# Second PSUM bank for the input transposes, with reordered weight preparation, round-1 tail and attention-weight cuts

A Trainium2 kernel in raw Bass, reviewed for correctness before it was run.

## The reference

~~~python
import numpy as np
import jax
import jax.numpy as jnp
def _softmax(x, axis=-1):
    return jax.nn.softmax(x, axis=axis)
def _gelu(x):
    return jax.nn.gelu(x, approximate=True)
def _silu(x):
    return jax.nn.silu(x)
def _sigmoid(x):
    return jax.nn.sigmoid(x)
def _layernorm(x, axis=-1, eps=1e-05):
    m = jnp.mean(x, axis=axis, keepdims=True)
    v = jnp.var(x, axis=axis, keepdims=True)
    return (x - m) / jnp.sqrt(v + eps)
def _scatter_add(tgt, idx, src, axis=0):
    return tgt.at[idx].add(src)
def _segment_sum(src, seg, n):
    return jax.ops.segment_sum(src, seg, n)
kernel_name = 'mk_macaron_d1_jaxref_r4_87b581'
def setup_inputs(seed: int=0):
    np.random.seed(seed)
    _w = jnp.asarray
    def _L0_attn_setup():
        import jax, jax.numpy as jnp
        import numpy as np
        EPS = 1e-15
        HEAD_DIM = 32
        PAD_VAL = 1.0
        key = jax.random.key(seed)
        k1, k2, k3, k4 = jax.random.split(key, 4)
        B, N, C = (2, 1024, 512)
        s = 1.0 / np.sqrt(C).astype(np.float32)
        x = jax.random.normal(k1, (B, N, C), jnp.float32)
        w_qkv = jax.random.normal(k2, (3 * C, C), jnp.float32) * s
        w_proj = jax.random.normal(k3, (C, C), jnp.float32) * s
        b_proj = jax.random.normal(k4, (C,), jnp.float32) * 0.01
        return {'x': x, 'w_qkv': w_qkv, 'w_proj': w_proj, 'b_proj': b_proj}
    _L0_attn_in = _L0_attn_setup()
    def _L0_ffn_setup():
        import jax, jax.numpy as jnp
        import numpy as np
        GROUP_SIZE = 64
        def ternary_quant(w_fp32, g=GROUP_SIZE):
            w = w_fp32.astype(jnp.bfloat16)
            w_g = w.reshape(-1, g)
            scale = jnp.clip(jnp.mean(jnp.abs(w_g), axis=-1, keepdims=True), 1e-08, None)
            q = jnp.clip(jnp.round(w_g / scale), -1, 1)
            w_hat = (q * scale).reshape(w.shape)
            return w + jax.lax.stop_gradient(w_hat - w)
        def rms_norm(x):
            eps = jnp.finfo(x.dtype).eps.astype(jnp.float32)
            xf = x.astype(jnp.float32)
            inv = jax.lax.rsqrt(jnp.mean(xf * xf, axis=-1, keepdims=True) + eps)
            return (xf * inv).astype(x.dtype)
        key = jax.random.key(seed)
        k1, k2, k3 = jax.random.split(key, 3)
        B, S, D = (2, 512, 512)
        H = 4 * D
        x = jax.random.normal(k1, (B, S, D), dtype=jnp.float32).astype(jnp.bfloat16)
        w_gate_up = jax.random.normal(k2, (2 * H, D), dtype=jnp.float32) * 0.02
        w_proj = jax.random.normal(k3, (D, H), dtype=jnp.float32) * 0.02
        return {'x': x, 'w_gate_up': w_gate_up, 'w_proj': w_proj}
    _L0_ffn_in = _L0_ffn_setup()
    _d = {'L0_attn_x': _L0_attn_in['x'], 'L0_attn_w_qkv': _L0_attn_in['w_qkv'], 'L0_attn_w_proj': _L0_attn_in['w_proj'], 'L0_attn_b_proj': _L0_attn_in['b_proj'], 'L0_ffn_w_gate_up': _L0_ffn_in['w_gate_up'], 'L0_ffn_w_proj': _L0_ffn_in['w_proj']}
    _x0 = _d['L0_attn_x']
    _d['L0_attn_x'] = jax.random.normal(jax.random.fold_in(jax.random.key(seed), 1), (4, 512, 512), dtype=_x0.dtype)
    del _x0
    return _d
def reference(L0_attn_x, L0_attn_w_qkv, L0_attn_w_proj, L0_attn_b_proj, L0_ffn_w_gate_up, L0_ffn_w_proj):
    def _L0_attn_ref(x, w_qkv, w_proj, b_proj):
        import jax, jax.numpy as jnp
        import numpy as np
        EPS = 1e-15
        HEAD_DIM = 32
        PAD_VAL = 1.0
        B, N, C = x.shape
        d = HEAD_DIM
        h = C // d
        qkv = (x @ w_qkv.T).reshape(B, N, 3, C)
        q, k, v = (qkv[:, :, 0], qkv[:, :, 1], qkv[:, :, 2])
        def to_heads(t):
            return t.reshape(B, N, h, d).transpose(0, 2, 3, 1)
        q = jax.nn.relu(to_heads(q))
        k = jax.nn.relu(to_heads(k))
        v = to_heads(v)
        v_pad = jnp.pad(v, ((0, 0), (0, 0), (0, 1), (0, 0)), constant_values=PAD_VAL)
        vk = jnp.einsum('bhen,bhdn->bhed', v_pad, k)
        out = jnp.einsum('bhed,bhdn->bhen', vk, q)
        out = out[:, :, :-1] / (out[:, :, -1:] + EPS)
        out = out.reshape(B, C, N).transpose(0, 2, 1)
        return out @ w_proj.T + b_proj
    def _L0_ffn_ref(x, w_gate_up, w_proj):
        import jax, jax.numpy as jnp
        import numpy as np
        GROUP_SIZE = 64
        def ternary_quant(w_fp32, g=GROUP_SIZE):
            w = w_fp32.astype(jnp.bfloat16)
            w_g = w.reshape(-1, g)
            scale = jnp.clip(jnp.mean(jnp.abs(w_g), axis=-1, keepdims=True), 1e-08, None)
            q = jnp.clip(jnp.round(w_g / scale), -1, 1)
            w_hat = (q * scale).reshape(w.shape)
            return w + jax.lax.stop_gradient(w_hat - w)
        def rms_norm(x):
            eps = jnp.finfo(x.dtype).eps.astype(jnp.float32)
            xf = x.astype(jnp.float32)
            inv = jax.lax.rsqrt(jnp.mean(xf * xf, axis=-1, keepdims=True) + eps)
            return (xf * inv).astype(x.dtype)
        wq_gu = ternary_quant(w_gate_up)
        gu = jnp.einsum('bsd,hd->bsh', x, wq_gu)
        gate, up = jnp.split(gu, 2, axis=-1)
        h = jax.nn.silu(gate) * up
        hn = rms_norm(h)
        wq_p = ternary_quant(w_proj)
        return jnp.einsum('bsh,dh->bsd', hn, wq_p)
    x = L0_attn_x
    x = x + 0.5 * _L0_ffn_ref(_layernorm(x, axis=-1), L0_ffn_w_gate_up, L0_ffn_w_proj)
    x = x + _L0_attn_ref(_layernorm(x, axis=-1), L0_attn_w_qkv, L0_attn_w_proj, L0_attn_b_proj)
    x = x + 0.5 * _L0_ffn_ref(_layernorm(x, axis=-1), L0_ffn_w_gate_up, L0_ffn_w_proj)
    return x
_drawn_inputs = setup_inputs
def setup_inputs(seed=0):
    import zlib
    import numpy as np
    out = dict(_drawn_inputs(seed))
    spreads = {}
    factors = {'L0_attn_b_proj': 6.522}
    for name, (base, spread) in spreads.items():
        noise = np.random.default_rng([zlib.crc32(name.encode()), seed]).standard_normal(out[name].shape)
        drawn = base * np.exp(spread * noise) if base else spread * noise
        out[name] = jnp.asarray(drawn.astype(out[name].dtype))
    for name, factor in factors.items():
        out[name] = (out[name] * factor).astype(out[name].dtype)
    return out
~~~

## The kernel before

This version passed the check below.

Parts that the change does not touch are left out, as marked.

~~~python
from contextlib import ExitStack
import concourse.bass as bass
from concourse import mybir
F32, F16, BF16 = mybir.dt.float32, mybir.dt.float16, mybir.dt.bfloat16
U16, U32 = mybir.dt.uint16, mybir.dt.uint32
ALU, ACT, AX = mybir.AluOpType, mybir.ActivationFunctionType, mybir.AxisListType
P = 128
BLOCKS, TOK, D = 4, 512, 512
HID = 2048
TILES = TOK // P
DC = D // P
HC = HID // P
GROUP = 64
PIECE = 1024
GU_PIECES, PIECES = 16, 24
GPP = PIECE // GROUP
UNITS = 16
HEAD = 32
HPG = P // HEAD
KV_W = P + HPG
ROUNDS = 12
XN, HN = 2.0 ** 11, 2.0 ** 10
GU_OUT = 2.0 / XN
FFN_OUT = 0.5 * 2.0 / HN
WA, QK = 2.0 ** 12, 2.0 ** 8
QKV_OUT = QK / (XN * WA)
CREDIT = 2
# ... lines 28 to 44 left out
KV_USE, TILE_USE = proj_orders()
# ... lines 46 to 53 left out
def macaron_kernel(nc, x_in, w_qkv, w_proj, b_proj, w_gate_up, w_down, out):
    ctx = ExitStack()
    def sb(name, shape, dt):
        return ctx.enter_context(nc.sbuf_tensor(name, shape, dt))
    def pb(name, shape, dt):
        return ctx.enter_context(nc.psum_tensor(name, shape, dt))
    def sem(name):
        return ctx.enter_context(nc.semaphore(name))
    with ctx:
# ... lines 63 to 116 left out
        w_bf = [region(att_w, 4096 + 1024 * i, 1024, BF16) for i in range(2)]
        w_thr = [region(att_w, 6144 + 1024 * i, 1024, BF16) for i in range(2)]
        w_abs = region(att_w, 8192, 1024, BF16)
        w_sign = region(att_w, 9216, 1024, BF16)
        w_half = [region(att_w, 10240 + 1024 * i, 1024, BF16) for i in range(2)]
        w_hat = [region(att_w, 12288 + 1024 * i, 1024, BF16) for i in range(2)]
        w_q = [region(att_w, 14336 + 1024 * i, 1024, BF16) for i in range(2)]
        gate_ps = pb("gate_ps", [P, 2, TOK], F32)
        up_ps = pb("up_ps", [P, 2, TOK], F32)
        proj_ps = pb("proj_ps", [P, 2, D], F32)
        t_ps = pb("t_ps", [P, 2 * DC, P], F16)
        aux_ps = pb("aux_ps", [P, TOK], F32)
        x_here = [sem(f"x_here{b}") for b in range(BLOCKS)]
        bias_here = sem("bias_here")
        raw_here = [sem(f"raw_here{i}") for i in range(2)]
        aw_here = [sem(f"aw_here{i}") for i in range(2)]
        out_stored = sem("out_stored")
        zeroed = sem("zeroed")
        consts = sem("consts")
        wb_done = sem("wb_done")
        half_done = sem("half_done")
        asum_done = sem("asum_done")
        mean_done = sem("mean_done")
        sign_done = sem("sign_done")
        over_done = sem("over_done")
# ... lines 142 to 248 left out
        def _(pool):
# ... lines 250 to 276 left out
            def difference(p, i):
                pool.wait_ge(what_done, p + 1)
                pool.wait_ge(half_done, p + 1)
                nc.gpsimd.tensor_tensor(w_hat[i], w_hat[i], w_half[i], ALU.subtract).then_inc(wr_done, 1)
            def final_weights(p, i, read):
                pool.wait_ge(wr_done, p + 1)
                if type(read) is not int or read > 0:
                    pool.wait_ge(wt_done, read)
                nc.gpsimd.tensor_tensor(w_q[i], w_half[i], w_hat[i], ALU.add).then_inc(wq_done, 1)
            rstd(0)
            clear_acc(0)
# ... lines 288 to 298 left out
            for n in range(1, ROUNDS):
# ... lines 300 to 314 left out
                if n < ROUNDS - 2:
                    rstd(n + 2)
            pool.wait_ge(inv_ready, ffn_no(ROUNDS - 1) + 1)
            for j in range(2, HC, 3):
                nc.gpsimd.tensor_tensor(hbuf[:, j, :], hbuf[:, j, :], inv_b[:, :], ALU.mult).then_inc(pool_normed, 1)
        @block.scalar
        def _(act):
            act.sem_inc(gate_used, CREDIT)
            act.sem_inc(abs_done, 1)
            act.sem_inc(aw_placed, 1)
            def no_register_wait():
                act.sem_inc(act_passed, 1)
            def x_high(i, t):
                act.wait_ge(lnx_done, i + 1)
                no_register_wait()
                nc.scalar.activation(xn[:, 0, bass.ds(t * D, D)], lnx[:, :], ACT.Copy).then_inc(xhi_done, 1)
            def place_xT(i, t):
                act.wait_ge(tT_done, i + 1)
                nc.scalar.activation(xT[:, :, t * P:(t + 1) * P], t_ps[:, :, :], ACT.Copy).then_inc(xT_done, 1)
            def silu_gate(i, s):
                act.wait_ge(gate_done, i + 1)
                act.wait_ge(up_used, i + 1)
                nc.scalar.activation(silu[:, s, :], gate_ps[:, s, :], ACT.Silu, scale=GU_OUT).then_inc(gate_used, 1)
            def square(i, c, j):
                act.wait_ge(up_used, i + 1 + CREDIT)
                act.wait_ge(acc_done, c + 1)
                no_register_wait()
                nc.scalar.activation(sq[:, :], hbuf[:, j, :] if type(j) is int else
                                     hbuf[:, :, :].rearrange("p j n -> p (j n)")[:, bass.ds(j * TOK, TOK)],
                                     ACT.Square).then_inc(sq_done, 1)
            hflat = hbuf[:, :, :].rearrange("p j n -> p (j n)")
# ... lines 346 to 350 left out
            def spread_inverse(n):
                act.wait_ge(bc_done, ffn_no(n) + 1)
                nc.scalar.activation(inv_b[:, :], aux_ps[:, :], ACT.Copy).then_inc(inv_ready, 1)
            def to_bf16(i, here, dve_read):
                act.wait_ge(raw_here[i], here)
                if type(dve_read) is not int or dve_read > 0:
                    act.wait_ge(what_done, dve_read)
                nc.scalar.activation(w_bf[i], w_raw[i], ACT.Copy).then_inc(wb_done, 1)
            def halve(i):
                nc.scalar.activation(w_half[i], w_raw[i], ACT.Copy, scale=0.5).then_inc(half_done, 1)
            def spread_scales(p, i):
                act.wait_ge(hs_done, p + 1)
                nc.scalar.activation(w_thr[i].rearrange("p (g e) -> p g e", e=GROUP),
                                     hs[:, i, :].rearrange("p (g o) -> p g o", o=1)
                                     .broadcast_to([P, GPP, GROUP]), ACT.Copy).then_inc(thr_done, 1)
            def place_gate_up(p):
                act.wait_ge(wt_done, p + 1)
                nc.scalar.activation(gu_w[:, :, :].rearrange("p k (s f) -> p s k f", s=2)[:, :, :, p * P:(p + 1) * P],
                                     proj_ps[:, p % 2, :].bitcast(BF16).rearrange("p (s k m) -> p s k m", s=2, k=DC),
                                     ACT.Copy).then_inc(w_placed, 1)
            def place_down(i, d):
                act.wait_ge(wt_done, d * 2 + (GU_PIECES + i + 1))
                no_register_wait()
                nc.scalar.activation(down_w[:, 8 * i:8 * i + 8, bass.ds(d * P, P)],
                                     proj_ps[:, i, :].bitcast(BF16).rearrange("p (j m) -> p j m", j=8), ACT.Copy)\
                  .then_inc(w_placed, 1)
            to_bf16(0, 16, 0)
            halve(0)
            spread_scales(0, 0)
            for t in range(TILES):
                act.wait_ge(lnx_done, t + 1)
                nc.scalar.activation(xn[:, 0, t * D:(t + 1) * D], (lnx, inv_b)[t % 2][:, :], ACT.Copy)\
                  .then_inc(xhi_done, 1)
            for t in range(TILES):
                place_xT(t, t)
            for it in range(GU_PIECES + 4):
                if it < GU_PIECES:
                    if it:
                        spread_scales(it, it % 2)
                    q = it + 1
                    to_bf16(q % 2, 16 * (q // 2 + 1), q - 1)
                if it in LN1_AT:
                    x_high(TILES + LN1_AT.index(it), LN1_AT.index(it))
                if 3 <= it < GU_PIECES + 3:
                    silu_gate(it - 3, (it - 3) % 2)
                if 2 <= it < GU_PIECES + 2:
                    place_gate_up(it - 2)
                if it >= 4:
                    square(it - 4, it - 4, it - 4)
                if it < GU_PIECES:
                    if q % 2 == 0:
                        act.wait_ge(wq_done, q // 2)
                    elif q > 1:
                        act.wait_ge(wq_odd_done, (q - 1) // 2)
                    halve(q % 2)
            for t in range(TILES):
                place_xT(TILES + t, t)
            spread_inverse(0)
            def cut_high(w, k, here):
                act.wait_ge(aw_here[k], here)
                no_register_wait()
                nc.scalar.activation(aw_cut[k][:, 0, :], aw_raw[:, k, :], ACT.Copy,
                                     scale=r_unit[:, bass.ds(w, 1)]).then_inc(awhi_done, 1)
            def place_unit(w, k):
                act.wait_ge(awt_done, w + 1)
                no_register_wait()
                nc.scalar.activation(
                    att_w[:, :].rearrange("p (a u m) -> p a (u m)", a=2 * DC, u=UNITS)[:, :, bass.ds(w * P, P)],
                    aux_ps[:, :].bitcast(F16).rearrange("p (a m) -> p a m", a=2 * DC) if k == 0 else t_ps[:, :, :],
                    ACT.Copy).then_inc(aw_placed, 1)
            def place_oT(n, t):
                act.wait_ge(oT_done, TILES * (n - 4) + t + 1)
# ... lines 423 to 425 left out
            def output_high(n, t):
                act.wait_ge(up_used, pair_base(n) + 6 + t + 1 + CREDIT)
                nc.scalar.activation(on[:, 0, t * D:(t + 1) * D], o_buf[t % 2][:, :], ACT.Copy).then_inc(ohi_done, 1)
            def ffn_turn(n, t):
                f, pb0, norm = ffn_no(n), pair_base(n), is_ffn(n - 1)
                for i in range(2):
# ... lines 432 to 451 left out
                    for s in range(2):
                        j = 2 * i + s
                        square(t * 4 + (pb0 + j), t * 4 + (HC * f + j), t * 4 + j)
                        if n == 2:
# ... lines 456 to 458 left out
                            nc.scalar.activation(aw_hl[:, 1, :], aw_raw[:, s, :], ACT.Abs,
                                                 accum_out=rowsum[:, bass.ds(t * 4 + j, 1)]).then_inc(abs_done, 1)
                    if n == 1:
                        if not last:
                            if first:
                                act.wait_ge(wq_odd_done, GU_PIECES // 2)
                            else:
                                act.wait_ge(wq_done, t * 2 + (GU_PIECES // 2 + i))
                            halve(q)
                        if not first:
                            place_down(1 - i, t if i else t - 1)
            for n in range(1, ROUNDS):
# ... lines 471 to 485 left out
                else:
                    a = n - 4
                    for u in range(6):
                        if norm:
                            for c in (2 * u, 2 * u + 1):
                                h_high(HC * 3 + c, c, hn)
                            act.wait_ge(lo_done, HC * 3 + 2 * u + 1)
                        act.wait_ge(gate_done, pb0 + u + 1)
                        nc.scalar.activation(hbuf[:, 2 * u, :], gate_ps[:, u % 2, :],
# ... lines 495 to 503 left out
                if n == ROUNDS - 1:
                    spread_inverse(n)
                    for j in range(HC):
                        if j % 3 == 2:
                            act.wait_ge(pool_normed, j // 3 + 1)
                        else:
                            act.wait_ge(normed, HC * 7 + j + 1 - (j + 1) // 3)
                        nc.scalar.activation(last_hn4[:, 0, j, :], hbuf[:, j, :], ACT.Copy).then_inc(hi_done, 1)
                else:
                    for t in range(TILES):
                        if n == 8:
                            place_oT(7, t)
                        place_xT(TILES * (n + 1) + t, t)
                        if n == 1 and t == 0:
                            place_down(1, TILES - 1)
                        if t == 2 and is_ffn(n) and n != 8:
                            spread_inverse(n)
                    if n == 8:
                        spread_inverse(n)
                if not is_ffn(n):
                    for t in range(TILES):
                        i = pb0 + 6 + t
                        act.wait_ge(gate_done, i + 1)
                        if a == 0:
                            act.wait_ge(lo_done, HC * 4)
                        else:
                            act.wait_ge(olo_done, TILES * a)
                        nc.scalar.activation(hbuf[:, 12 + t, 0:2 * KV_W], gate_ps[:, i % 2, 0:2 * KV_W], ACT.Copy)\
                          .then_inc(gate_used, 1)
                        if t:
# ... lines 534 to 536 left out
        def _(dve):
# ... lines 538 to 563 left out
            def ln_apply(n, t):
                if n or t:
                    dve.wait_ge(xn_done, t + TILES * n)
                nc.vector.tensor_scalar(lnx[:, :], x_tile(n % 4, t), mv[:, bass.ds(t * 2, 1)], rs[:, bass.ds(t, 1)],
                                        ALU.subtract, ALU.mult).then_inc(lnx_done, 1)
            def x_low(n, t):
                dve.wait_ge(xhi_done, t + (TILES * n + 1))
                nc.vector.tensor_tensor(xn[:, 1, bass.ds(t * D, D)], lnx[:, :], xn[:, 0, bass.ds(t * D, D)],
                                        ALU.subtract).then_inc(xn_done, 1)
            def hidden(i, j, s, lows=0):
                if type(lows) is not int or lows:
# ... lines 575 to 586 left out
            def mean_squares(n):
                f = ffn_no(n)
                dve.wait_ge(ss_done, f + 1)
                nc.vector.tensor_scalar(ms[:, :], aux_ps[:, 0:TILES], HN ** -2.0 / HID, 1.1920929e-07 * HN ** -2.0,
                                        ALU.mult, ALU.add).then_inc(ms_done, 1)
                dve.wait_ge(inv_done, f + 1)
                for t in range(TILES):
# ... lines 594 to 596 left out
            def output_tile(n, t):
# ... lines 598 to 600 left out
                if is_ffn(n):
                    nc.vector.scalar_tensor_tensor(out=tile, in0=proj_ps[:, use % 2, :], scalar=FFN_OUT, in1=tile,
                                                   op0=ALU.mult, op1=ALU.add).then_inc(proj_used, 1)
                else:
                    nc.vector.scalar_tensor_tensor(out=tile, in0=proj_ps[:, use % 2, :], scalar=y_scale[:, 0:1],
                                                   in1=tile, op0=ALU.mult, op1=ALU.add).then_inc(proj_used, 1)
                    dve.wait_ge(proj_used, use + 1 + CREDIT)
                    nc.vector.tensor_tensor(tile, tile, bias[:, :], ALU.add).then_inc(xb_done, 1)
            def group_scales(p, i, read):
                dve.wait_ge(wb_done, p + 1)
                nc.vector.tensor_reduce(out=asum[:, :], in_=w_bf[i].rearrange("p (g e) -> p g e", e=GROUP),
                                        axis=AX.X, op=ALU.add, apply_absolute_value=True).then_inc(asum_done, 1)
                if type(read) is not int or read > 0:
                    dve.wait_ge(what_done, read)
                dve.wait_ge(asum_done, p + 1)
                nc.vector.tensor_scalar(sbf[:, :], asum[:, :], 1.0 / GROUP, None, ALU.mult).then_inc(mean_done, 1)
                nc.vector.tensor_scalar(w_abs.bitcast(U16), w_bf[i].bitcast(U16), 0x7FFF, None, ALU.bitwise_and)
                dve.wait_ge(mean_done, p + 1)
                nc.vector.tensor_scalar(hs[:, i, :], sbf[:, :], 1e-8, 0.5, ALU.max, ALU.mult).then_inc(hs_done, 1)
                nc.vector.tensor_scalar(w_sign.bitcast(U16), w_bf[i].bitcast(U16), 0x8000, None,
                                        ALU.bitwise_and).then_inc(sign_done, 1)
            def ternary(p, i, free_sem, free):
# ... lines 623 to 625 left out
                dve.wait_ge(over_done, p + 1)
                nc.vector.tensor_tensor(w_abs, w_abs, w_thr[i], ALU.mult).then_inc(size_done, 1)
                dve.wait_ge(size_done, p + 1)
                if type(free) is not int or free > 0:
                    dve.wait_ge(free_sem, free)
                nc.vector.tensor_tensor(w_hat[i].bitcast(U16), w_abs.bitcast(U16), w_sign.bitcast(U16),
                                        ALU.bitwise_or).then_inc(what_done, 1)
            def odd_final_weights(p):
                dve.wait_ge(wr_done, p + 1)
                if p > 1:
                    dve.wait_ge(wt_done, p - 1)
                nc.vector.tensor_tensor(w_q[1], w_half[1], w_hat[1], ALU.add).then_inc(wq_odd_done, 1)
            group_scales(0, 0, 0)
            for t in range(TILES):
                ln_stats(0, t)
            ternary(0, 0, wq_done, 0)
            dve.wait_ge(rs_done, 1)
            for t in range(TILES + 1):
                if t < TILES:
                    if t >= 2:
                        dve.wait_ge(xn_done, t - 1)
                    nc.vector.tensor_scalar((lnx, inv_b)[t % 2][:, :], x_tile(0, t), mv[:, 2 * t:2 * t + 1],
                                            rs[:, t:t + 1], ALU.subtract, ALU.mult).then_inc(lnx_done, 1)
                if t:
                    dve.wait_ge(xhi_done, t)
                    nc.vector.tensor_tensor(xn[:, 1, (t - 1) * D:t * D], (lnx, inv_b)[(t - 1) % 2][:, :],
                                            xn[:, 0, (t - 1) * D:t * D], ALU.subtract).then_inc(xn_done, 1)
            for it in range(GU_PIECES + 3):
                if 1 <= it < GU_PIECES:
                    ternary(it, it % 2, wq_odd_done if it % 2 else wq_done, (it - 1) // 2 if it % 2 else it // 2)
                if it in LN1_AT:
                    dve.wait_ge(rs_done, 2)
                    ln_apply(1, LN1_AT.index(it))
                if it + 1 < GU_PIECES:
                    group_scales(it + 1, (it + 1) % 2, it + 1)
                if it in LN1_AT:
                    x_low(1, LN1_AT.index(it))
                if it % 2 == 0 and 2 <= it <= GU_PIECES:
                    odd_final_weights(it - 1)
                if it == 3:
                    for t in range(TILES):
                        ln_stats(1, t)
                if it >= 3:
                    hidden(it - 3, it - 3, (it - 3) % 2)
            mean_squares(0)
            for t in range(TILES):
# ... lines 672 to 677 left out
            def attention_scales():
# ... lines 679 to 688 left out
                nc.vector.tensor_scalar(y_scale[:, :], gexp[:, 0:1], gexp[:, 1:2], 0.25 / (QK * WA),
                                        ALU.mult, ALU.mult).then_inc(scales_done, 1)
                dve.wait_ge(scales_done, 1)
            def ffn_turn(n, t):
                pb0, norm = pair_base(n), is_ffn(n - 1)
                for i in range(2):
# ... lines 695 to 705 left out
                    for s in range(2):
                        j = 2 * i + s
                        if norm:
                            h_low(t * 4 + (HC * ffn_no(n - 1) + j), t * 4 + j, hn)
                        hidden(t * 4 + (pb0 + j), t * 4 + j, s,
                               t * 4 + (HC * ffn_no(n - 1) + j + 1) if norm else 0)
                        if n == 1 and s == 0:
                            if type(t) is int and i == 1:
                                ternary(p, i, wq_odd_done, GU_PIECES // 2)
                            else:
                                ternary(p, i, wq_done, t * 2 + (GU_PIECES // 2 + i - 1) if type(t) is not int
                                        else GU_PIECES // 2)
                    if n == 3:
                        for k in range(2):
                            w = t * 4 + (2 * i + k)
                            dve.wait_ge(awhi_done, w + 1)
                            nc.vector.scalar_tensor_tensor(out=aw_cut[k][:, 1, :], in0=aw_raw[:, k, :],
                                                           scalar=r_unit[:, bass.ds(w, 1)], in1=aw_cut[k][:, 0, :],
                                                           op0=ALU.mult, op1=ALU.subtract).then_inc(awlo_done, 1)
            def output_low(a, t):
                dve.wait_ge(ohi_done, TILES * a + t + 1)
                nc.vector.tensor_tensor(on[:, 1, t * D:(t + 1) * D], o_buf[t % 2][:, :], on[:, 0, t * D:(t + 1) * D],
                                        ALU.subtract).then_inc(olo_done, 1)
            for n in range(1, ROUNDS):
                f, pb0 = ffn_no(n), pair_base(n)
                norm = is_ffn(n - 1)
                if n < ROUNDS - 1:
                    dve.wait_ge(rs_done, n + 2)
                if norm:
                    dve.wait_ge(inv_ready, ffn_no(n - 1) + 1)
                if n == 3:
# ... lines 737 to 744 left out
                else:
                    a = n - 4
                    for u in range(6):
# ... lines 748 to 754 left out
                        if norm:
                            dve.wait_ge(lo_done, HC * 3 + 2 * u + 2)
                        dve.wait_ge(up_done, pb0 + u + 1)
                        if u in (2, 3):
                            nc.vector.tensor_scalar(hbuf[:, 2 * u + 1, :], up_ps[:, u % 2, :], QKV_OUT, None,
                                                    ALU.mult).then_inc(up_used, 1)
                        else:
                            nc.vector.tensor_scalar(hbuf[:, 2 * u + 1, :], up_ps[:, u % 2, :], QKV_OUT, 0.0,
                                                    ALU.mult, ALU.max).then_inc(up_used, 1)
                        if u < TILES:
                            x_low(n + 1, u)
# ... lines 766 to 771 left out
                    nc.vector.tensor_tensor(kv_rhs[:, :, 0:P],
                                            proj_ps[:, use % 2, :].rearrange("p (g m) -> p g m", g=DC),
                                            mask[:, :].rearrange("p (o m) -> p o m", o=1).broadcast_to([P, DC, P]),
                                            ALU.mult).then_inc(proj_used, 1)
                    dve.wait_ge(proj_done, use + 2)
                    for g in range(DC):
# ... lines 778 to 823 left out
                            last = nc.vector.tensor_tensor(
                                o_buf[t % 2][:, 256 * s:256 * s + 256].rearrange("p (g h e) -> p g h e", g=2, h=HPG),
                                halves[s][:, :, 0:P].rearrange("p g (h e) -> p g h e", h=HPG),
                                den[:, 8 * s:8 * s + 8].rearrange("p (g h o) -> p g h o", g=2, o=1)
                                .broadcast_to([P, 2, HPG, HEAD]), ALU.mult)
                        last.then_inc(up_used, 1)
                        if t:
                            output_low(a, t - 1)
                    output_low(a, TILES - 1)
        @block.tensor
        def _(pe):
            pe.wait_ge(consts, 5)
            def transpose_x(i, t):
                pe.wait_ge(xn_done, i + 1)
                if i >= 1:
                    pe.wait_ge(xT_done, i)
                for r in range(2):
                    for k in range(DC):
                        mm = nc.tensor.transpose(t_ps[:, r * DC + k, :], xn[:, r, t * D + k * P:t * D + (k + 1) * P],
                                                 ident16[:, :])
                mm.then_inc(tT_done, 1)
            def gate_up(i, j, s):
                for ps, done, used, first in ((gate_ps, gate_done, gate_used, 0), (up_ps, up_done, up_used, HID)):
                    pe.wait_ge(used, i + 1)
                    for k in range(DC):
                        for r in range(2):
                            mm = nc.tensor.matmul(ps[:, s, :], gu_w[:, k, bass.ds(j * P + first, P)],
                                                  xT[:, r * DC + k, :], start=(k + r == 0),
                                                  stop=(k == DC - 1 and r == 1))
                    mm.then_inc(done, 1)
            def sum_squares(n):
                f = ffn_no(n)
# ... lines 856 to 858 left out
                for t in range(TILES):
                    mm = nc.tensor.matmul(aux_ps[:, t:t + 1], acc[:, t * P:(t + 1) * P], ones[:, 0:1],
                                          start=True, stop=True)
                mm.then_inc(ss_done, 1)
            def spread_inverse(n):
                pe.wait_ge(diag_done, ffn_no(n) + 1)
                nc.tensor.matmul(aux_ps[:, :], ones[:, :], diag[:, :], start=True, stop=True).then_inc(bc_done, 1)
            def project(n, t, between=None):
                use = TILE_USE[n] + t
# ... lines 868 to 875 left out
                for m, (lhs, rhs) in enumerate(terms):
                    if n == ROUNDS - 1 and t == 0 and m % 2 == 0:
                        pe.wait_ge(lo_done, HC * 7 + m // 2 + 1)
                    mm = nc.tensor.matmul(proj_ps[:, use % 2, :], lhs, rhs, start=(m == 0), stop=(m == len(terms) - 1))
                    if between is not None and m == between[0]:
                        between[1](n + 1)
                mm.then_inc(proj_done, 1)
            def transpose_weights(i, ready_sem, ready, placed):
                pe.wait_ge(ready_sem, ready)
                if type(placed) is not int or placed > 0:
                    pe.wait_ge(w_placed, placed)
                for m in range(8):
                    mm = nc.tensor.transpose(proj_ps[:, i, :].bitcast(BF16)[:, m * P:(m + 1) * P],
                                             w_q[i][:, m * P:(m + 1) * P], identb[:, :])
                mm.then_inc(wt_done, 1)
            def transpose_units(t, i):
                pe.wait_ge(awlo_done, t * 4 + 2 * i)
                pe.wait_ge(aw_placed, t * 4 + (2 * i - 1))
                for k in range(2):
                    for m in range(2 * DC):
                        dst = aux_ps[:, :].bitcast(F16)[:, m * P:(m + 1) * P] if k == 0 else t_ps[:, m, :]
                        mm = nc.tensor.transpose(dst, aw_cut[k][:, m // DC, (m % DC) * P:(m % DC + 1) * P],
                                                 ident16[:, :])
                    mm.then_inc(awt_done, 1)
            def transpose_output(n, t):
                done = TILES * (n - 4) + t
# ... lines 902 to 906 left out
                for m in range(2 * DC):
                    c = t * D + (m % DC) * P
                    mm = nc.tensor.transpose(aux_ps[:, :].bitcast(F16)[:, m * P:(m + 1) * P], on[:, m // DC, c:c + P],
                                             ident16[:, :])
                mm.then_inc(oT_done, 1)
            def ffn_turn(n, t):
                pb0 = pair_base(n)
                for i in range(2):
                    first = type(t) is int and t == 0 and i == 0
                    for s in range(2):
                        j = 2 * i + s
                        gate_up(t * 4 + (pb0 + j), t * 4 + j, s)
                        if n == 3 and s == 0 and not first:
                            transpose_units(t, i)
                    if n == 1 and not first:
                        transpose_weights(1 - i, wq_done, t * 2 + (GU_PIECES // 2 + i), t * 2 + (GU_PIECES - 2 + i))
            for t in range(TILES):
                transpose_x(t, t)
            transpose_weights(0, wq_done, 1, 0)
            for p in range(1, GU_PIECES + 1):
                if p < GU_PIECES:
                    if p % 2:
                        transpose_weights(1, wq_odd_done, (p + 1) // 2, p - 1)
                    else:
                        transpose_weights(0, wq_done, p // 2 + 1, p - 1)
                if p == 1:
                    pe.wait_ge(xT_done, TILES)
                pe.wait_ge(w_placed, p)
                gate_up(p - 1, p - 1, (p - 1) % 2)
            for t in range(TILES):
                transpose_x(TILES + t, t)
                if t == 1:
                    sum_squares(0)
            spread_inverse(0)
            for n in range(1, ROUNDS):
                f, pb0 = ffn_no(n), pair_base(n)
                pe.wait_ge(xT_done, TILES * (n + 1))
                if is_ffn(n):
                    if n == 3:
                        pe.wait_ge(inv_ready, 3)
                    lo = 1 if n in (1, 3) else 0
                    for t in range(0, lo):
                        ffn_turn(n, t)
# ... lines 950 to 953 left out
                else:
                    pe.wait_ge(aw_placed, UNITS + 1)
                    for u in range(6):
                        for ps, done, used, side in ((gate_ps, gate_done, gate_used, 0), (up_ps, up_done, up_used, 1)):
# ... lines 958 to 960 left out
                            for m, (k, r, s) in enumerate(terms):
# ... lines 962 to 966 left out
                                mm = nc.tensor.matmul(ps[:, u % 2, :], lhs, rhs, start=(m == 0),
                                                      stop=(m == len(terms) - 1))
                            mm.then_inc(done, 1)
                        if n >= 5 and 1 <= u <= TILES:
                            transpose_output(n - 1, u - 1)
# ... lines 972 to 975 left out
                    for g in range(DC):
                        for t in range(TILES):
                            mm = nc.tensor.matmul(proj_ps[:, use % 2, g * P:(g + 1) * P], hbuf[:, t, g * P:(g + 1) * P],
                                                  hbuf[:, 4 + t, g * P:(g + 1) * P], start=(t == 0),
                                                  stop=(t == TILES - 1))
                    mm.then_inc(proj_done, 1)
                    pe.wait_ge(proj_used, use + 2)
                    for g in range(DC):
                        for t in range(TILES):
                            mm = nc.tensor.matmul(proj_ps[:, (use + 1) % 2, g:g + 1], hbuf[:, t, g * P:(g + 1) * P],
                                                  ones[:, 0:1], start=(t == 0), stop=(t == TILES - 1))
                    mm.then_inc(proj_done, 1)
                if n == 8:
                    for t in range(TILES):
                        transpose_output(7, t)
                        transpose_x(TILES * (n + 1) + t, t)
                    pe.wait_ge(oT_placed, 16)
                elif is_ffn(n - 1):
                    pe.wait_ge(lo_done, HC * (ffn_no(n - 1) + 1))
                else:
                    pe.wait_ge(oT_placed, TILES * (n - 4))
                if n == 3:
                    pe.wait_ge(aw_placed, UNITS + 1)
                for t in range(TILES):
                    if n < ROUNDS - 1 and n != 8:
                        transpose_x(TILES * (n + 1) + t, t)
                    if n == 1 and t == 0:
                        transpose_weights(1, wq_done, PIECES - GU_PIECES // 2, PIECES - 2)
                        pe.wait_ge(w_placed, PIECES)
                    if n == ROUNDS - 1 and t < 2:
                        project(n - 1, t, ((24, sum_squares), (16, spread_inverse))[t])
                    else:
                        project(n - 1, t)
                    if is_ffn(n) and n < ROUNDS - 1:
                        if t == 0:
                            sum_squares(n)
                        elif t == 2:
                            spread_inverse(n)
                if not is_ffn(n):
                    pe.wait_ge(proj_used, KV_USE[n] + 2 + CREDIT)
                    pe.wait_ge(gate_used, pb0 + 6 + CREDIT)
                    pe.wait_ge(up_used, pb0 + 6 + CREDIT)
                    for t in range(TILES):
                        i = pb0 + 6 + t
                        for ps, done, used, g0 in ((gate_ps, gate_done, gate_used, 0), (up_ps, up_done, up_used, 2)):
                            pe.wait_ge(used, i + 1)
                            for g in (g0, g0 + 1):
                                c = (g - g0) * KV_W
                                mm = nc.tensor.matmul(ps[:, i % 2, c:c + KV_W], hbuf[:, 8 + g, t * P:(t + 1) * P],
                                                      kv_rhs[:, g, :], start=True, stop=True)
                            mm.then_inc(done, 1)
            for t in range(TILES):
                project(ROUNDS - 1, t)
_INS = ['L0_attn_x', 'L0_attn_w_qkv', 'L0_attn_w_proj', 'L0_attn_b_proj', 'L0_ffn_w_gate_up', 'L0_ffn_w_proj']
def kernel(**inputs):
# ... lines 1031 to 1036 left out
    for name in _INS:
        a = _np.ascontiguousarray(inputs[name])
        arrays[f"in_{name}_dram"] = a
        args.append(nc.dram_tensor(f"in_{name}_dram", a.shape, _mybir.dt.from_np(a.dtype), kind="ExternalInput").ap())
    out = nc.dram_tensor("out_0_dram", (BLOCKS, TOK, D), _mybir.dt.float32, kind="ExternalOutput").ap()
# ... lines 1042 to 1045 left out
~~~

## The change

The change shortens the start of round 0 by letting the four x transposes alternate between `t_ps` and a float16 view of the idle half of `proj_ps`, so that TensorE need not wait for each ScalarE copy. Piece 1 of the gate/up weights is converted, halved and scaled before the layernorm work, and each later `spread_scales` moves ahead of the halving. In round 1 all four transposes and the last down piece are done before the first projection. In round 3 the low halves of the attention-weight cuts are made after the first hidden chunk of a pair.

~~~diff
--- before.py
+++ after.py
@@ -125,8 +125,9 @@
         up_ps = pb("up_ps", [P, 2, TOK], F32)
         proj_ps = pb("proj_ps", [P, 2, D], F32)
         t_ps = pb("t_ps", [P, 2 * DC, P], F16)
         aux_ps = pb("aux_ps", [P, TOK], F32)
+        t2_ps = proj_ps[:, 1, :].bitcast(F16).rearrange("p (a m) -> p a m", a=2 * DC)
         x_here = [sem(f"x_here{b}") for b in range(BLOCKS)]
         bias_here = sem("bias_here")
         raw_here = [sem(f"raw_here{i}") for i in range(2)]
         aw_here = [sem(f"aw_here{i}") for i in range(2)]
@@ -327,11 +328,11 @@
             def x_high(i, t):
                 act.wait_ge(lnx_done, i + 1)
                 no_register_wait()
                 nc.scalar.activation(xn[:, 0, bass.ds(t * D, D)], lnx[:, :], ACT.Copy).then_inc(xhi_done, 1)
-            def place_xT(i, t):
+            def place_xT(i, t, bank=t_ps):
                 act.wait_ge(tT_done, i + 1)
-                nc.scalar.activation(xT[:, :, t * P:(t + 1) * P], t_ps[:, :, :], ACT.Copy).then_inc(xT_done, 1)
+                nc.scalar.activation(xT[:, :, t * P:(t + 1) * P], bank[:, :, :], ACT.Copy).then_inc(xT_done, 1)
             def silu_gate(i, s):
                 act.wait_ge(gate_done, i + 1)
                 act.wait_ge(up_used, i + 1)
                 nc.scalar.activation(silu[:, s, :], gate_ps[:, s, :], ACT.Silu, scale=GU_OUT).then_inc(gate_used, 1)
@@ -376,36 +377,40 @@
                   .then_inc(w_placed, 1)
             to_bf16(0, 16, 0)
             halve(0)
             spread_scales(0, 0)
+            to_bf16(1, 16, 0)
+            halve(1)
             for t in range(TILES):
                 act.wait_ge(lnx_done, t + 1)
-                nc.scalar.activation(xn[:, 0, t * D:(t + 1) * D], (lnx, inv_b)[t % 2][:, :], ACT.Copy)\
-                  .then_inc(xhi_done, 1)
+                nc.scalar.activation(xn[:, 0, t * D:(t + 1) * D], (lnx, inv_b)[t % 2][:, :], ACT.Copy)                  .then_inc(xhi_done, 1)
             for t in range(TILES):
-                place_xT(t, t)
-            for it in range(GU_PIECES + 4):
+                place_xT(t, t, (t_ps, t2_ps)[t % 2])
+            spread_scales(1, 1)
+            for it in range(1, GU_PIECES + 4):
+                q = it + 1
                 if it < GU_PIECES:
-                    if it:
-                        spread_scales(it, it % 2)
-                    q = it + 1
                     to_bf16(q % 2, 16 * (q // 2 + 1), q - 1)
                 if it in LN1_AT:
                     x_high(TILES + LN1_AT.index(it), LN1_AT.index(it))
                 if 3 <= it < GU_PIECES + 3:
                     silu_gate(it - 3, (it - 3) % 2)
-                if 2 <= it < GU_PIECES + 2:
+                if it == 1:
+                    place_gate_up(0)
+                elif 3 <= it < GU_PIECES + 2:
                     place_gate_up(it - 2)
                 if it >= 4:
                     square(it - 4, it - 4, it - 4)
+                if q < GU_PIECES:
+                    spread_scales(q, q % 2)
                 if it < GU_PIECES:
                     if q % 2 == 0:
                         act.wait_ge(wq_done, q // 2)
-                    elif q > 1:
+                    else:
                         act.wait_ge(wq_odd_done, (q - 1) // 2)
                     halve(q % 2)
             for t in range(TILES):
-                place_xT(TILES + t, t)
+                place_xT(TILES + t, t, (t_ps, t2_ps)[t % 2])
             spread_inverse(0)
             def cut_high(w, k, here):
                 act.wait_ge(aw_here[k], here)
                 no_register_wait()
@@ -513,13 +518,13 @@
                     for t in range(TILES):
                         if n == 8:
                             place_oT(7, t)
                         place_xT(TILES * (n + 1) + t, t)
-                        if n == 1 and t == 0:
+                        if n == 1 and t == TILES - 1:
                             place_down(1, TILES - 1)
-                        if t == 2 and is_ffn(n) and n != 8:
+                        if t == 2 and is_ffn(n) and n not in (1, 8):
                             spread_inverse(n)
-                    if n == 8:
+                    if n in (1, 8):
                         spread_inverse(n)
                 if not is_ffn(n):
                     for t in range(TILES):
                         i = pb0 + 6 + t
@@ -638,8 +643,9 @@
             group_scales(0, 0, 0)
             for t in range(TILES):
                 ln_stats(0, t)
             ternary(0, 0, wq_done, 0)
+            group_scales(1, 1, 1)
             dve.wait_ge(rs_done, 1)
             for t in range(TILES + 1):
                 if t < TILES:
                     if t >= 2:
@@ -655,9 +661,9 @@
                     ternary(it, it % 2, wq_odd_done if it % 2 else wq_done, (it - 1) // 2 if it % 2 else it // 2)
                 if it in LN1_AT:
                     dve.wait_ge(rs_done, 2)
                     ln_apply(1, LN1_AT.index(it))
-                if it + 1 < GU_PIECES:
+                if it and it + 1 < GU_PIECES:
                     group_scales(it + 1, (it + 1) % 2, it + 1)
                 if it in LN1_AT:
                     x_low(1, LN1_AT.index(it))
                 if it % 2 == 0 and 2 <= it <= GU_PIECES:
@@ -714,15 +720,16 @@
                                 ternary(p, i, wq_odd_done, GU_PIECES // 2)
                             else:
                                 ternary(p, i, wq_done, t * 2 + (GU_PIECES // 2 + i - 1) if type(t) is not int
                                         else GU_PIECES // 2)
-                    if n == 3:
-                        for k in range(2):
-                            w = t * 4 + (2 * i + k)
-                            dve.wait_ge(awhi_done, w + 1)
-                            nc.vector.scalar_tensor_tensor(out=aw_cut[k][:, 1, :], in0=aw_raw[:, k, :],
-                                                           scalar=r_unit[:, bass.ds(w, 1)], in1=aw_cut[k][:, 0, :],
-                                                           op0=ALU.mult, op1=ALU.subtract).then_inc(awlo_done, 1)
+                        if n == 3 and s == 0:
+                            for k in range(2):
+                                w = t * 4 + (2 * i + k)
+                                dve.wait_ge(awhi_done, w + 1)
+                                nc.vector.scalar_tensor_tensor(out=aw_cut[k][:, 1, :], in0=aw_raw[:, k, :],
+                                                               scalar=r_unit[:, bass.ds(w, 1)],
+                                                               in1=aw_cut[k][:, 0, :], op0=ALU.mult,
+                                                               op1=ALU.subtract).then_inc(awlo_done, 1)
             def output_low(a, t):
                 dve.wait_ge(ohi_done, TILES * a + t + 1)
                 nc.vector.tensor_tensor(on[:, 1, t * D:(t + 1) * D], o_buf[t % 2][:, :], on[:, 0, t * D:(t + 1) * D],
                                         ALU.subtract).then_inc(olo_done, 1)
@@ -832,15 +839,16 @@
                     output_low(a, TILES - 1)
         @block.tensor
         def _(pe):
             pe.wait_ge(consts, 5)
-            def transpose_x(i, t):
+            def transpose_x(i, t, two_banks=False):
                 pe.wait_ge(xn_done, i + 1)
-                if i >= 1:
-                    pe.wait_ge(xT_done, i)
+                if i >= (2 if two_banks else 1):
+                    pe.wait_ge(xT_done, i - (1 if two_banks else 0))
+                bank = t2_ps if two_banks and t % 2 else t_ps
                 for r in range(2):
                     for k in range(DC):
-                        mm = nc.tensor.transpose(t_ps[:, r * DC + k, :], xn[:, r, t * D + k * P:t * D + (k + 1) * P],
+                        mm = nc.tensor.transpose(bank[:, r * DC + k, :], xn[:, r, t * D + k * P:t * D + (k + 1) * P],
                                                  ident16[:, :])
                 mm.then_inc(tT_done, 1)
             def gate_up(i, j, s):
                 for ps, done, used, first in ((gate_ps, gate_done, gate_used, 0), (up_ps, up_done, up_used, HID)):
@@ -920,22 +928,23 @@
                             transpose_units(t, i)
                     if n == 1 and not first:
                         transpose_weights(1 - i, wq_done, t * 2 + (GU_PIECES // 2 + i), t * 2 + (GU_PIECES - 2 + i))
             for t in range(TILES):
-                transpose_x(t, t)
+                transpose_x(t, t, True)
             transpose_weights(0, wq_done, 1, 0)
-            for p in range(1, GU_PIECES + 1):
-                if p < GU_PIECES:
-                    if p % 2:
-                        transpose_weights(1, wq_odd_done, (p + 1) // 2, p - 1)
-                    else:
-                        transpose_weights(0, wq_done, p // 2 + 1, p - 1)
-                if p == 1:
-                    pe.wait_ge(xT_done, TILES)
-                pe.wait_ge(w_placed, p)
-                gate_up(p - 1, p - 1, (p - 1) % 2)
+            pe.wait_ge(xT_done, TILES)
+            for p in range(GU_PIECES):
+                q = p + 1
+                if q % 2:
+                    if q < GU_PIECES:
+                        transpose_weights(1, wq_odd_done, (q + 1) // 2, q - 1)
+                elif q < GU_PIECES:
+                    transpose_weights(0, wq_done, q // 2 + 1, q - 1)
+                pe.wait_ge(w_placed, p + 1)
+                gate_up(p, p, p % 2)
+            pe.wait_ge(w_placed, GU_PIECES)
             for t in range(TILES):
-                transpose_x(TILES + t, t)
+                transpose_x(TILES + t, t, True)
                 if t == 1:
                     sum_squares(0)
             spread_inverse(0)
             for n in range(1, ROUNDS):
@@ -989,20 +998,23 @@
                     for t in range(TILES):
                         transpose_output(7, t)
                         transpose_x(TILES * (n + 1) + t, t)
                     pe.wait_ge(oT_placed, 16)
+                elif n == 1:
+                    for t in range(TILES):
+                        transpose_x(TILES * (n + 1) + t, t)
+                    transpose_weights(1, wq_done, PIECES - GU_PIECES // 2, PIECES - 2)
+                    pe.wait_ge(lo_done, HC)
+                    pe.wait_ge(w_placed, PIECES)
                 elif is_ffn(n - 1):
                     pe.wait_ge(lo_done, HC * (ffn_no(n - 1) + 1))
                 else:
                     pe.wait_ge(oT_placed, TILES * (n - 4))
                 if n == 3:
                     pe.wait_ge(aw_placed, UNITS + 1)
                 for t in range(TILES):
-                    if n < ROUNDS - 1 and n != 8:
+                    if n < ROUNDS - 1 and n not in (1, 8):
                         transpose_x(TILES * (n + 1) + t, t)
-                    if n == 1 and t == 0:
-                        transpose_weights(1, wq_done, PIECES - GU_PIECES // 2, PIECES - 2)
-                        pe.wait_ge(w_placed, PIECES)
                     if n == ROUNDS - 1 and t < 2:
                         project(n - 1, t, ((24, sum_squares), (16, spread_inverse))[t])
                     else:
                         project(n - 1, t)
~~~

## The check

The check is the build for the chip, then a run in the instruction-level simulator with its race detector on. The run must end, and the outputs must be finite and agree with the reference within bounds. The ways it can end:

A. it passes
B. a data race: two accesses to the same memory (SBUF, PSUM or DRAM) that nothing orders, a PSUM bank conflict among them
C. a semaphore race: a wait that different increments can meet, or an increment or clear that is not ordered with a wait and can change what the wait sees
D. deadlock or hang: instructions wait on each other for ever, whether the build finds the cycle, the simulator stops, or the run times out
E. NaN or inf turns up in an output or on the way
F. wrong values: finite, but they differ from the reference by more than the check allows
G. a read of memory that was never written or still holds another tile's data, or an access out of bounds
H. the build refuses the kernel: no space, an operand or instruction that the hardware rules do not allow, or a check of the builder such as low-precision accumulation
I. the chip stops the program with an error

## The review, before the run

**The shared bank `t2_ps`.** It is `proj_ps[:, 1, :]` viewed as F16, 1024 elements, exactly one 2 KiB bank. Gate, up, proj, t and aux use 2+2+2+1+1 banks, so the view meets neither `t_ps` nor `proj_ps[:, 0]`.
- First pass: tiles 1 and 3 write it. Tile 2 waits `xT_done` 1 and tile 3 waits `xT_done` 2, which frees the right bank each time.
- `transpose_weights(1, wq_odd_done, 1, 0)` has no `w_placed` wait and overwrites this bank. The moved `pe.wait_ge(xT_done, TILES)` now stands before it, so `place_xT(3)` has finished reading.
- Second pass: i=4..7 wait `xT_done` 3..6. `t_ps` was last read at 3 and `t2_ps` at 4, so these suffice. Piece 15 also used the bank; `w_placed` 16 is awaited first.
- The next weight transpose into the bank is round 1, t=1, i=0. It follows `pe.wait_ge(xT_done, TILES * (n + 1))`, which is 8.
- ScalarE picks `(t_ps, t2_ps)[t % 2]`, matching TensorE. Dtype and shape agree; `aux_ps` already uses the same bitcast and rearrange.

**Counts on ScalarE in round 0.**
- `to_bf16`: 0, 1, then q=2..16, which is 17 as before.
- `halve`: also 17.
- `spread_scales`: 0, 1, then 2..15, which is 16.
- `place_gate_up`: 0 at it=1, then 1..15 at it=3..17, which is 16 in order.
- Dropping it=0 loses no `LN1_AT` entry. `ln_apply(1, …)` needs `rs_done` 2, whose statistics come at it=3.

**Earlier `spread_scales(q)`.** It now precedes `halve(q)`, so `hs_done` q+1 must not need that halving.
- VectorE reaches `group_scales(q)` after `ternary(q-1)`. That needs threshold q-1 (spread one trip earlier) and, for an even piece, the final weights of piece q-3.
- `group_scales(q)` itself needs `wb_done` q+1, issued at the head of the same ScalarE trip.
- Example, it=2: `to_bf16(3)`, then `spread_scales(3)` waits `hs_done` 4, then `wq_odd_done` 1 comes from `odd_final_weights(1)`, which needs only `half_done` 2. There is no cycle.
- Overwriting `w_thr[i]` is safe: `hs_done` p+1 follows a wait for `what_done` p, so `ternary(p-2)` is finished.

**Early `group_scales(1, 1, 1)`.** `w_abs` and `w_sign` are single buffers. The call follows `ternary(0)` and waits `what_done` 1. Its `wb_done` 2 comes from `to_bf16(1)`, which ScalarE issues before it waits for layernorm data.

**Round 1 tail.**
- TensorE does transposes 8..11, piece 23, then the `lo_done` and `w_placed` 24 waits, then the projections.
- ScalarE does `place_xT` 8..11, `place_down(1, 3)`, then `spread_inverse`. Leaving the latter at t=2 would have closed a cycle, because its `bc_done` comes after the projections; it was moved too.
- Transposes 9..11 need x_low for all tiles before any projection. The register-indexed `ln_apply` and `x_low` point to the hidden part of `ffn_turn`, and round 8 already uses this order.

**Round 3 cuts.**
- The number of `awlo_done` increments is unchanged: two per (t, i).
- VectorE now waits for both `awhi_done` values before `hidden` of s=1. ScalarE's `cut_high` calls must not wait for that chunk. The visible tail of its `ffn_turn` holds only squares and round-1 or round-2 work, so the cuts lie before the squares. The second SiLU waits for its own `gate_done` and, on `up_used`, only for an older count through the credit of two.
- The overwrite of `aw_cut[k]` stays behind `awhi_done`. `cut_high` itself overwrites the same tile's high half, so it must already follow the earlier unit's transposes.

**Other points.** The arithmetic is unchanged. No read precedes its first write. The credits on `gate_used` and `up_used` are untouched.

**Least trust.** The round-3 move, because the matching ScalarE lines are not shown; a mistake there would be a deadlock.

Chances: A 86%, B 4%, C 1%, D 5%, E 0.5%, F 1.5%, G 0.5%, H 1%, I 0.5%.

Forecast: A

## The result

The version passed the check.

## Which parts matter

Each of these was run through the same check:

- the change without its part at lines 924 to 1004 (from `transpose_x(t, t)`) of the kernel before: read memory that it had not written, or went out of bounds ("RuntimeError: Attempt to read data for psum tensor proj_ps (id: 3) accessed memory that's uninitialized")

## Why

The version passed, so the accesses were ordered well enough for the simulator and its race detector. The one run with a part left out bears on the shared PSUM bank.

**The choice of bank must agree on two engines.** `t2_ps` is a float16 view of `proj_ps[:, 1, :]`. TensorE chooses it with `bank = t2_ps if two_banks and t % 2 else t_ps`. ScalarE chooses it with `place_xT(t, t, (t_ps, t2_ps)[t % 2])`. The semaphores `tT_done` and `xT_done` carry only a count, so they do not check that the banks match.

The run without the TensorE part (lines 924 to 1004) shows this. Without `True` at the calls, TensorE put every tile in `t_ps`. By the code, ScalarE's second call, t = 1, then reads `proj_ps[:, 1, :]`. The first weight transposed into that half is piece 1, which TensorE reaches only after all four x transposes, so nothing had written it yet. The simulator reported that "psum tensor proj_ps (id: 3) accessed memory that's uninitialized". The full change writes tiles 1 and 3 there first.

That run left out two hunks together, the start and the round-1 tail. The fault it met belongs to the start, so it says nothing certain about the tail.

**Reuse of the shared half.**
- In the first pass tile 2 waits for `xT_done` 1 and tile 3 for 2, one count looser than before. That is right for two alternating banks and would be too loose for one.
- Piece 1 is then transposed into the same half with `placed` equal to 0, so `transpose_weights` adds no wait on a reader. `pe.wait_ge(xT_done, TILES)` now stands before the loop. In the old place, after that transpose, no direct wait would have kept piece 1 from overwriting tile 3 while ScalarE copied it. What would have remained is an indirect chain: piece 1's weights come after `ternary(1)`, which reads `w_thr[1]`, and ScalarE's `spread_scales(1, 1)` writes that after the four copies (not run).
- In the second pass, piece 15 was the last weight in that half. `gate_up(15)` is already preceded by a wait for `w_placed` 16. The added `pe.wait_ge(w_placed, GU_PIECES)` repeats it.

**Counts at the start.** ScalarE converts and halves pieces 0 and 1 ahead of the loop, then q = 2 to 16, which is 17 of each as before. Scales are spread for 0, 1, then 2 to 15. Placement takes piece 0 at it = 1 and pieces 1 to 15 at it = 3 to 17. VectorE's guard `if it and it + 1 < GU_PIECES` drops the second making of piece 1's scales. Without that guard `hs_done` and `mean_done` would run one ahead (not run).

**The round-1 tail.** TensorE now does four x transposes, the last down piece, `pe.wait_ge(w_placed, PIECES)`, and only then the projections with `spread_inverse` at t = 2. ScalarE does four `place_xT`, then `place_down(1, TILES - 1)`, then `spread_inverse`. Had ScalarE kept `spread_inverse` at t = 2, it would have stood before that `place_down`. ScalarE would then have waited for `bc_done`, while TensorE waited for `w_placed` ahead of the matmul that raises `bc_done` (not run).

**Round 3.** The low cuts still give two `awlo_done` per (t, i). VectorE now waits for both `awhi_done` before its second `hidden`. ScalarE's cuts must therefore not need that second chunk. The pass agrees with this, but the lines that place them are left out above and no run isolates the move.

## On a chip

A simulator pass does not show that TensorE and ScalarE never touch the shared `proj_ps` half at once on silicon; the Trainium skill's page "PSUM — Partial Sum Buffer" says the hardware neither arbitrates nor stalls there but raises an error, so the semaphore waits in the code must carry it. Whether the second bank saves any time is shown by nothing above.

## The review in hindsight

The forecast was right. The step that decided it was the pair of checks on the shared bank: "ScalarE picks `(t_ps, t2_ps)[t % 2]`, matching TensorE", and the finding that the moved `pe.wait_ge(xT_done, TILES)` stands before the first weight transpose into that half. The run with the TensorE part left out, which also undid the moved wait, failed on the first of these.

On the round-1 tail the review was right that a cycle would close "because its `bc_done` comes after the projections". The closing link is TensorE's wait for `w_placed` 24, which the review lists one bullet earlier, raised by a `place_down` that would stand behind ScalarE's `spread_inverse`. One small flaw did no harm. The review limited the wait on piece q-3's final weights to "an even piece"; the call passes `(it - 1) // 2` for odd pieces, which is a wait on q-3 too. VectorE makes those weights itself one trip earlier, so nothing changes.

It was fair to name round 3 as the least trusted place, since the matching ScalarE lines are left out.

## What to carry to other kernels

When a producer starts to alternate between two buffers, check that every consumer call picks by the same index, because a counting semaphore orders the handover but does not say which buffer holds the data. The run with one engine's half of such a change left out ended in a read of unwritten PSUM. When the second buffer is borrowed from another tensor, find that tensor's first and last use around the loan and the wait that separates each from it.
